# A change to a kernel

A Trainium2 kernel in raw Bass. Each change is traced through the code before it is run; then its result is given, and at the end why.

## The inputs

From the reference program:

~~~python
kernel_name = 'mk_decoder_preln_d2_seqx_r8_1dfb91'
~~~

The reference program's inputs, by name, type and shape:

~~~text
x: float32 [8, 128, 128]
ctx_1024: float32 [8, 128, 128]
mask_Bx1xSxS2_ik1: int32 [8, 1, 128, 128]
L0_attn_W_in: float32 [128, 128]
L0_attn_W_val: float32 [128, 128]
L0_attn_W_q: float32 [128, 128]
L0_attn_W_mix: float32 [4, 128]
L0_attn_W_rout: float32 [128, 128]
L0_attn_W_up: float32 [128, 128]
L0_attn_W_gate: float32 [128, 128]
L0_attn_W_down: float32 [128, 128]
L0_attn_logit_decay: float32 [4, 32]
L0_attn_initial_state: float32 [4, 32]
L0_xattn_Wq: float32 [128, 128]
L0_xattn_bq: float32 [128]
L0_xattn_Wk: float32 [128, 128]
L0_xattn_bk: float32 [128]
L0_xattn_Wv: float32 [128, 128]
L0_xattn_bv: float32 [128]
L0_xattn_Wo: float32 [128, 128]
L0_xattn_bo: float32 [128]
L0_ffn_router_w: float32 [16, 128]
L0_ffn_bias: float32 [16]
L0_ffn_gate_w: float32 [16, 128, 128]
L0_ffn_up_w: float32 [16, 128, 128]
L0_ffn_down_w: float32 [16, 128, 128]
L0_ffn_sh_gate_w: float32 [128, 256]
L0_ffn_sh_up_w: float32 [128, 256]
L0_ffn_sh_down_w: float32 [256, 128]
L1_attn_lt_w_in: float32 [384, 128]
L1_attn_lt_b_in: float32 [384]
L1_attn_lt_w_out: float32 [128, 128]
L1_attn_lt_b_out: float32 [128]
L1_attn_st_w_in: float32 [384, 128]
L1_attn_st_b_in: float32 [384]
L1_attn_st_w_out: float32 [128, 128]
L1_attn_st_b_out: float32 [128]
L1_attn_protos: float32 [8, 128]
L1_attn_fus_w: float32 [128, 256]
L1_attn_fus_b: float32 [128]
L1_ffn_centroids: float32 [8, 128]
L1_ffn_W1: float32 [8, 128, 512]
L1_ffn_b1: float32 [8, 512]
L1_ffn_W2: float32 [8, 512, 128]
L1_ffn_b2: float32 [8, 128]
~~~

## The kernel

This version passes the check below. Parts that the changes do not touch are left out, as marked.

~~~python
from contextlib import ExitStack
import concourse.bass as bass
from concourse import mybir
F32 = mybir.dt.float32
F16 = mybir.dt.float16
BF16 = mybir.dt.bfloat16
I32 = mybir.dt.int32
ALU = mybir.AluOpType
ACT = mybir.ActivationFunctionType
X = mybir.AxisListType.X
B, S, D = 8, 128, 128
H, HD = 16, 8
G, J = 4, 4
SLOT = 32
SPLIT_ROWS = 24
BITS = 6
MAX_SCALE = 256.0
# ... lines 18 to 24 stand in the diff
HALF = 4
SEGS = 8
PAD = 8
SENTINEL, TAKEN = -3e38, 3e38
class Pair:
    def __init__(self, kind, i, n, norm):
        self.kind, self.i, self.n, self.norm = kind, i, n, norm
def one(ap):
    return ap.rearrange("p a n -> p (a n)")
def program(nc, A, out):
    ctx = ExitStack()
    with ctx:
        def sb(name, shape, dt=F32):
            return ctx.enter_context(nc.sbuf_tensor(name, shape, dt))
        def pb(name, cols):
            return ctx.enter_context(nc.psum_tensor(name, [128, cols], F32))
# ... lines 41 to 56 stand in the diff
        ones_f = sb("ones_f", [128, 128])
        ones_h = sb("ones_h", [2, 128], F16)
        rope = sb("rope", [128, 512])
        small = sb("small", [128, 24 + 2 * BITS * SEGS])
        wa = sb("wa", [128, 7 * D + NS])
        decay_in = sb("decay_in", [128, 2])
        wb = sb("wb", [128, 6 * D])
        wd = sb("wd", [128, 10 * D + SEGS])
# ... lines 65 to 71 left out
        b2_sb = sb("b2_sb", [E1, D])
# ... lines 73 to 79 left out
        mix_rep = sb("mix_rep", [128, B, D])
        ctxT = sb("ctxT", [128, 2, S])
        ctx_tok = sb("ctx_tok", [128, 2, D])
        mask_in = sb("mask_in", [128, 2, S], I32)
        qkv = sb("qkv", [128, 2, 3 * D])
        rope_c = sb("rope_c", [128, 2, 2 * D])
        rope_s = sb("rope_s", [128, 2, 2 * D])
# ... lines 87 to 100 left out
        ao = sb("ao", [128, 2, D])
        aoT = sb("aoT", [128, 2, 2, S])
        longT = sb("longT", [128, 2, S])
        short = sb("short", [128, 2, D])
        shortT = sb("shortT", [128, 2, S])
        lone = sb("lone", [128, 2, 2])
        lone_x = sb("lone_x", [128, 2, D])
# ... lines 108 to 110 left out
        seg_cnt = sb("seg_cnt", [128, 2, SEGS])
        seg_code = sb("seg_code", [128, 2, 2 * BITS, SEGS])
        seg_bits = sb("seg_bits", [128, 2, 2 * BITS])
# ... lines 114 to 120 stand in the diff
        grp = sb("grp", [128, B, 4])
        cmp_a = sb("cmp_a", [128, B * 4, 4])
        cmp_b = sb("cmp_b", [128, B * 4, 4])
# ... lines 124 to 142 left out
        bk4, bk5, bk6, bk7 = (pb(f"bk{n}", 512) for n in (4, 5, 6, 7))
        bk7h = bk7[:, :].bitcast(F16)
        bank_a, bank_b = sc[0][:, 0:512], sc[0][:, 512:1024]
        bank_c, bank_d = sc[1][:, 0:512], sc[1][:, 512:1024]
# ... lines 147 to 159 stand in the diff
        qk_ps, v_ps, rope_m, rope_rd, qkv_sb, v_sb = (
            sem(n) for n in ("qk_ps", "v_ps", "rope_m", "rope_rd", "qkv_sb", "v_sb"))
        u_hi, u_lo, u_stack_ps, u_qkT, u_s, u_max, u_mhi, u_m, u_qm_ps, u_qmT = (
            sem("u_" + n) for n in ("hi", "lo", "stack_ps", "qkT", "s", "max", "mhi", "m", "qm_ps", "qmT"))
        u_st, u_exp, u_phi_a, u_phi_d, u_plo_d, u_plo_p, u_vhi, u_vlo, u_av, u_rsum, u_norm, u_ao = (
            sem("u_" + n) for n in ("st", "exp", "phi_a", "phi_d", "plo_d", "plo_p", "vhi", "vlo", "av", "rsum",
                                    "norm", "ao"))
        aoT_ps, aoT_sb, o_ps = (sem(n) for n in ("aoT_ps", "aoT_sb", "o_ps"))
        d_seg_ps, d_onehot, d_bits_m, d_bits, d_cnt_ps, d_long_ps, d_long, d_short_ps, d_lx, d_short, d_shT_ps, d_shT, e_mask, e_q, e_any = (
            sem(n) for n in ("d_seg_ps", "d_onehot", "d_bits_m", "d_bits", "d_cnt_ps", "d_long_ps", "d_long",
                             "d_short_ps", "d_lx", "d_short", "d_shT_ps", "d_shT", "e_mask", "e_q", "e_any"))
        r_ps, r_low, r_exp, r_step, gT_ps, gT_sb, b2_ps, b2_add = (
            sem(n) for n in ("r_ps", "r_low", "r_exp", "r_step", "gT_ps", "gT_sb", "b2_ps", "b2_add"))
        c_gu, c_silu, c_act, c_y, c_acc = (sem("c_" + n) for n in ("gu", "silu", "act", "y", "acc"))
        f_h, f_gelu, f_y, f_acc = (sem("f_" + n) for n in ("h", "gelu", "y", "acc"))
        XN_B, XN_C, XN_D, XN_F = 8, 16, 24, 40
        XT_B, XT_C, XT_D, XT_F = 2, 6, 8, 12
        LN_B, LN_C, LN_D, LN_F = 2, 6, 8, 16
# ... lines 178 to 180 left out
        OUT_D = 6
        def cross(i):
            return Pair("cross", i, 2 * i, None)
        def long(j):
            first = isinstance(j, int) and j == 0
            return Pair("long", j, UNITS_D if first else UNITS_D - 2 + 6 * j, 0 if first else 2 * j - 1)
        def segment(j):
            first = isinstance(j, int) and j == 0
            return Pair("segment", j, UNITS_D + 2 if first else UNITS_D + 6 * j, None)
        def given(j):
            last = isinstance(j, int) and j == B // 2 - 1
            return Pair("given", j, UNITS_D + 22 if last else UNITS_D + 8 + 6 * j, 7 if last else 2 * j + 2)
        def stacks_of(p):
            return (q_seg, k_seg, SPLIT_ROWS + BITS) if p.kind == "segment" else (q_stack, k_stack, SPLIT_ROWS)
        def parts(p, s):
            if p.kind == "given":
                return xn[:, 2 + s, :], ctx_tok[:, s, :], ctx_tok[:, s, :]
            return qkv[:, s, 0:D], qkv[:, s, D:2 * D], qkv[:, s, 2 * D:]
        def attention_b(engine, stage):
            stage(cross(0), None, None)
            stage(cross(1), cross(0), None)
            with engine.Fori(1, B // 2 - 1) as i:
                stage(cross(i + 1), cross(i), cross(i - 1))
            last = B // 2 - 1
            stage(None, cross(last), cross(last - 1))
            stage(None, None, cross(last))
        def attention_de(engine, stage):
            stage(long(0), None, None)
            stage(segment(0), long(0), None)
            stage(long(1), segment(0), long(0))
            stage(segment(1), long(1), segment(0))
            with engine.Fori(1, B // 2 - 1) as j:
                stage(given(j - 1), segment(j), long(j), late=segment(j - 1))
                stage(long(j + 1), given(j - 1), segment(j))
                stage(segment(j + 1), long(j + 1), given(j - 1))
            last = B // 2 - 1
            stage(given(last - 1), segment(last), long(last), late=segment(last - 1))
            stage(None, given(last - 1), segment(last))
            stage(given(last), None, given(last - 1), late=segment(last))
            stage(None, given(last), None)
            stage(None, None, given(last))
        B_QK, B_V, B_O = 0, 512, 640
        B_LT, B_ST, B_STO, B_FUS = 768, 1152, 1536, 1664
        def seq(b):
            return one(x_all[:, bass.ds(b, 1), :]) if not isinstance(b, int) else x_all[:, b, :]
        block = ctx.enter_context(nc.Block())
        @block.sync
        def _(sp):
            sp.dma_start(x_all[:, :, :], A["x"].rearrange("b s d -> s b d")).then_inc(ld_x, 16)
            sp.dma_start(ident[:, :], A["ident"]).then_inc(ld_const, 16)
# ... lines 231 to 271 left out
            sp.wait_ge(f_acc, 2 * E1)
            sp.dma_start(out.rearrange("b s d -> s b d"), x_all[:, :, :]).then_inc(stored, 16)
# ... lines 274 to 281 stand in the diff
            pool.memset(v_split[:, :, :, 2 * HD:], 1.0)
            pool.memset(ranked[:, :, E0:], SENTINEL)
# ... lines 284 to 286 left out
            pool.wait_ge(ready, 2)
            pool.memset(k_stack[:, :, :].rearrange("p s (h c) -> p s h c", c=SLOT)[:, :, :, 24:26], MAX_SCALE)\
# ... lines 289 to 299 stand in the diff
                        pool.wait_ge(u_vhi, p.n + s + 1)
                        pool.tensor_tensor(v_split[:, s, :, HD:2 * HD], heads(v), v_split[:, s, :, 0:HD],
                                           ALU.subtract).then_inc(u_vlo, 1)
                if r:
                    q_all, k_all, _ = stacks_of(r)
                    for s in range(2):
                        qq, kk, _ = parts(r, s)
                        qs = q_all[:, s, :].rearrange("p (h c) -> p h c", c=SLOT)
                        ks = k_all[:, s, :].rearrange("p (h c) -> p h c", c=SLOT)
                        pool.wait_ge(u_hi, r.n + s + 1)
# ... lines 310 to 316 stand in the diff
                act.wait_ge(xnT_ps, count)
                act.activation(dst, src, ACT.Copy).then_inc(xnT_sb, 1)
            evac_xT(xnT_all[:, 0:512], bk4[:, :], 1)
            evac_xT(xnT_all[:, 512:1024], bk5[:, :], 2)
# ... lines 321 to 327 left out
            for k, (dst, banks) in enumerate(((cand, (bank_c, bank_d)), (local_gate, (bk4[:, :], bk5[:, :])))):
                for h in range(2):
                    act.wait_ge(a_proj, 3 + 2 * k + h)
                    act.activation(dst[:, h * 512:(h + 1) * 512], banks[h], ACT.Silu).then_inc(a_silu, 1)
# ... lines 332 to 335 left out
            def exps(n, s):
                for half in range(2):
                    act.wait_ge(u_st, 2 * n + half + 1)
                    act.activation(probs[:, s, half, :], sc[half][:, :], ACT.Exp, scale=HD ** -0.5).then_inc(u_exp, 1)
# ... lines 340 to 342 left out
            def inputs(r):
                for s in range(2):
                    if r.kind != "given" and not (isinstance(r.n, int) and r.n == 0):
                        act.wait_ge(u_vlo, r.n)
                    if r.kind == "cross":
                        act.wait_ge(v_ps, r.n + s + 1)
                        act.activation(qkv[:, s, 2 * D:], bk6[:, 384:512], ACT.Copy).then_inc(v_sb, 1)
                    elif r.kind != "given":
                        act.wait_ge(qk_ps, 8 + 4 * r.i + (2 if r.kind == "segment" else 0) + s + 1)
                        act.activation(qkv[:, s, :], bk5[:, 0:384], ACT.Copy).then_inc(qkv_sb, 1)
# ... lines 353 to 359 left out
            def evac_ao(count, kind):
                act.wait_ge(aoT_ps, count + 1)
                act.activation(aoT[:, kind, :, :].rearrange("p s t -> p (s t)"), bk4[:, 256:512], ACT.Copy)\
                   .then_inc(aoT_sb, 1)
            def outputs(q):
                if q.kind == "cross":
                    evac_ao(q.i, 0)
                elif q.kind == "long":
                    evac_ao(AO_D + 2 * q.i, 0)
                elif q.kind == "segment":
                    evac_ao(AO_D + 2 * q.i + 1, 1)
            def stage(r, p, q, late=None):
                if q:
                    exps(q.n, 0)
                if late:
                    act.wait_ge(d_long_ps, late.i + 1)
                    act.activation(longT[:, :, :].rearrange("p s t -> p (s t)"), bk5[:, 0:256], ACT.Identity,
# ... lines 377 to 382 left out
                if late:
                    act.wait_ge(d_shT_ps, late.i + 1)
                    act.activation(shortT[:, :, :].rearrange("p s t -> p (s t)"), bk5[:, 256:512], ACT.Copy)\
# ... lines 386 to 392 left out
                if r and r.kind in ("cross", "long"):
                    evac_xT(xnT[:, :], bk4[:, 0:256], (XT_B if r.kind == "cross" else XT_D) + r.i + 1)
# ... lines 395 to 401 left out
            evac_xT(xnT_all[:, 0:512], bk4[:, :], XT_C + 1)
            evac_xT(xnT_all[:, 512:1024], bk5[:, :], XT_C + 2)
            act.wait_ge(r_low, 1)
            act.activation(sg[:, :, :], sg[:, :, :], ACT.Exp, scale=-1.0)\
# ... lines 406 to 417 left out
            evac_xT(xnT_all[:, 0:512], bk4[:, :], XT_F + 1)
            evac_xT(xnT_all[:, 512:1024], bk5[:, :], XT_F + 2)
            act.wait_ge(r_low, 2)
            act.activation(sg[:, :, 0:E1], sg[:, :, 0:E1], ACT.Exp, scale=-1.0)\
# ... lines 422 to 431 left out
            with act.Fori(0, E1 // 2) as p:
                for k in range(4):
# ... lines 434 to 449 stand in the diff
            for b in range(B):
                if b % HALF == 0:
                    pe.wait_ge(xnT_sb, b // HALF + 1)
                mm = pe.matmul(bk6[:, NS * b:NS * b + NS], xnT_all[:, b * S:(b + 1) * S], wa[:, 7 * D:],
# ... lines 454 to 462 left out
            project(bk4[:, :], "gate", 0)
            project(bk5[:, :], "gate", 1)
# ... lines 465 to 471 left out
            for b in range(B):
                mm = pe.transpose((bk6, bk7)[b // HALF][:, b % HALF * 128:b % HALF * 128 + 128],
                                  mix_rep[:, b, :], ident[:, :])
            mm.then_inc(a_mixT, 1)
            for h in range(2):
# ... lines 477 to 479 left out
                for b in range(HALF):
                    t = slice(h * 512 + b * 128, h * 512 + b * 128 + 128)
                    dst = (bk4, bk5)[h][:, b * 128:(b + 1) * 128]
                    pe.matmul(dst, states[:, t], W["rout"], start=True, stop=False)
                    mm = pe.matmul(dst, local_gate[:, t], W["down"], start=False, stop=True)
                mm.then_inc(a_out, 1)
            def stack_T(p, q, s):
# ... lines 487 to 490 left out
                elif q:
                    pe.wait_ge(u_qmT, q.n + 2)
                if s == 0 and p.kind == "segment":
# ... lines 494 to 501 left out
            def mask_pass(dst, s, swap):
                wide = dst.rearrange("p (g q) -> p g q", g=G)
# ... lines 504 to 520 left out
            def scores(p, q, s):
                n = p.n + s
                rows = SPLIT_ROWS + BITS if p.kind == "segment" else SPLIT_ROWS
                pe.wait_ge(u_qkT, n + 1)
                for half in range(2):
                    if s == 1:
                        pe.wait_ge(u_max, 2 * n - 1 + half)
                    elif q:
                        pe.wait_ge(u_exp, 2 * q.n + 3 + half)
                    heads(s, half, rows, lambda r, g: qkT[r, s, g, :], lambda r, g: qkT[r, s, 4 + g, :],
                          p.kind == "given", False).then_inc(u_s, 1)
# ... lines 532 to 540 left out
            def scores_T(q, s):
                n = q.n + s
                pe.wait_ge(u_qmT, n + 1)
                for half in range(2):
                    if s == 1:
                        pe.wait_ge(u_exp, 2 * n - 1 + half)
                    heads(s, half, SLOT, lambda r, g: qkT[r, s, 4 + g, :], lambda r, g: qmT[r, s, g, :],
                          q.kind == "given", True).then_inc(u_st, 1)
            def values(n, s):
                pe.wait_ge(u_vlo, n + 1)
                if s == 1:
                    pe.wait_ge(u_norm, n)
# ... lines 553 to 562 left out
                            mm = pe.matmul(AV[:, h, :], p_lo[:, s, half, c], v_split[:, s, h, :],
                                           start=False, stop=True)
# ... lines 565 to 578 stand in the diff
                    for s in range(2):
                        if s == 1:
                            pe.wait_ge(rope_rd, r.n + 1)
                        add_bias(bk5[:, :], B_QK, 512)
                        out_q = bk5[:, :].rearrange("p (a b c) -> p a b c", a=2, b=2)
                        for k, lhs in enumerate((xnT[:, s * S:(s + 1) * S], ctxT[:, s, :])):
                            mm = pe.matmul(out_q[:, :, k, :], lhs,
                                           wb[:, 2 * k * D:2 * (k + 1) * D].rearrange("p (a c) -> p a c", a=2),
                                           start=False, stop=True, skip_group_check=True)
# ... lines 588 to 593 stand in the diff
                elif r.kind in ("long", "segment"):
                    at, bias, count = (0, B_LT, 4 * r.i) if r.kind == "long" else (3, B_ST, 4 * r.i + 2)
                    pe.wait_ge(xnT_sb, XT_D + r.i + 1)
                    for s in range(2):
                        if s == 1:
                            pe.wait_ge(qkv_sb, count + s)
# ... lines 600 to 609 stand in the diff
                for s in range(2):
                    mm = pe.matmul(bk6[:, 400 + 8 * s:408 + 8 * s], ones_f[:, :], onehot[:, s, :],
                                   start=True, stop=True)
                mm.then_inc(d_cnt_ps, 1)
            def outputs(r, q, late):
                if q.kind == "given":
                    return
                if late:
                    pe.wait_ge(x_done, OUT_D + late.i + 1)
                for s in range(2):
                    pe.wait_ge(u_ao, q.n + s + 1)
                    mm = pe.transpose(bk4[:, 256 + 128 * s:384 + 128 * s], ao[:, s, :], ident[:, :])
                mm.then_inc(aoT_ps, 1)
                if q.kind == "cross":
# ... lines 624 to 626 left out
                    for s in range(2):
                        add_bias(bk5[:, 128 * s:128 * s + 128], B_O, 128)
                        mm = pe.matmul(bk5[:, 128 * s:128 * s + 128], aoT[:, 0, s, :], wb[:, 5 * D:], start=False,
                                       stop=True, skip_group_check=True)
                    mm.then_inc(o_ps, 1)
            def late_projections(late, p):
# ... lines 633 to 635 left out
                pe.matmul(bk5[:, 0:256], wd[:, 6 * D:7 * D], aoT[:, 0, :, :].rearrange("p s t -> p (s t)"),
                          start=True, stop=True).then_inc(d_long_ps, 1)
                for s in range(2):
                    dst = bk4[:, 128 * s:128 * s + 128]
                    add_bias(dst, B_STO, 128)
                    mm = pe.matmul(dst, aoT[:, 1, s, :], wd[:, 7 * D:8 * D], start=False, stop=True,
                                   skip_group_check=True)
                mm.then_inc(d_short_ps, 1)
            def late_transposes(late):
                pe.wait_ge(d_short, late.i + 1)
                pe.wait_ge(d_long, late.i + 1)
                for s in range(2):
                    mm = pe.transpose(bk5[:, 256 + 128 * s:384 + 128 * s], short[:, s, :], ident[:, :])
                mm.then_inc(d_shT_ps, 1)
            def late_fusion(late):
                pe.wait_ge(d_shT, late.i + 1)
                for s in range(2):
                    dst = bk4[:, 128 * s:128 * s + 128]
                    add_bias(dst, B_FUS, 128)
                    pe.matmul(dst, longT[:, s, :], wd[:, 8 * D:9 * D], start=False, stop=False,
                              skip_group_check=True)
                    mm = pe.matmul(dst, shortT[:, s, :], wd[:, 9 * D:10 * D], start=False, stop=True,
                                   skip_group_check=True)
                mm.then_inc(o_ps, 1)
# ... lines 660 to 665 stand in the diff
                    stack_T(p, q, 0)
                if q:
# ... lines 668 to 670 left out
                if p:
                    if p.kind == "given":
# ... lines 673 to 687 left out
                    inputs(r, q)
                if p:
# ... lines 690 to 703 stand in the diff
                mm = pe.matmul(bk6[:, E0 * b:E0 * (b + 1)], xnT_all[:, b * S:(b + 1) * S], r_w[:, 0:E0],
                               start=True, stop=True)
# ... lines 706 to 713 left out
            def down(n, k, first):
                slot, h = k // 2, k % 2
                pe.wait_ge(c_act, n + 1)
                if not first:
                    pe.wait_ge(c_acc, n - 1)
                for b in range(HALF):
                    mm = pe.matmul((bk4, bk5)[h][:, b * 128:(b + 1) * 128], gated[:, h, b * 128:(b + 1) * 128],
# ... lines 721 to 732 left out
            for k in range(4):
                down(last + k, k, False)
# ... lines 735 to 742 stand in the diff
                mm = pe.matmul(bk6[:, E1 * b:E1 * (b + 1)], xnT_all[:, b * S:(b + 1) * S], r_w[:, E0:],
                               start=True, stop=True)
# ... lines 745 to 754 left out
            def mixed(n, k, first):
                slot, h = k // 2, k % 2
                pe.wait_ge(f_gelu, 4 * n + 4)
                if not first:
                    pe.wait_ge(f_acc, n - 1)
                for b in range(HALF):
                    for fc in range(FC1):
                        mm = pe.matmul((bk4, bk5)[h][:, b * 128:(b + 1) * 128],
# ... lines 763 to 768 left out
            for b in range(B):
                mm = pe.transpose((bk6, bk7)[b // HALF][0:E1, b % HALF * 128:b % HALF * 128 + 128], gates1[:, b, :],
                                  ident[:, :])
                if b % HALF == HALF - 1:
                    mm.then_inc(gT_ps, 1)
            for h in range(2):
                pe.wait_ge(gT_sb, h + 1)
                for b in range(HALF):
# ... lines 777 to 788 left out
            for k in range(4):
                if k < 3:
                    hidden(E1 // 2 - 1, last + k + 1, k + 1)
# ... lines 792 to 838 stand in the diff
            dve.tensor_copy(bias_hi[:, :], bias_in[:, :]).then_inc(made, 1)
            dve.wait_ge(made, 1)
            dve.tensor_tensor(bias_lo[:, :], bias_in[:, :], bias_hi[:, :], ALU.subtract).then_inc(made, 1)
# ... lines 842 to 844 left out
            def step(op):
                steps[0] += 1
                op.then_inc(a_scan, 1)
                dve.wait_ge(a_scan, steps[0])
            step(dve.tensor_reduce(mix_m[:, :], mix, X, ALU.max))
            dve.wait_ge(made, 2)
            dve.tensor_scalar(bias_lo[:, :], bias_lo[:, :], ident[0:2, 1:2], None, ALU.mult).then_inc(made, 1)
            dve.wait_ge(made, 3)
            dve.scalar_tensor_tensor(bias[:, :], bias_hi[:, :], ident[0:2, 0:1], bias_lo[:, :], ALU.mult, ALU.add)\
               .then_inc(made, 1)
            dve.tensor_tensor(mix_e[:, :, :], mix, mix_m[:, :].unsqueeze(2).to_broadcast([128, B, NS]), ALU.subtract)\
               .then_inc(a_sub, 1)
            dve.wait_ge(a_exp, 1)
            step(dve.tensor_reduce(mix_m[:, :], mix_e[:, :, :], X, ALU.add))
            step(dve.reciprocal(mix_m[:, :], mix_m[:, :]))
            step(dve.tensor_tensor(mix_e[:, :, :], mix_e[:, :, :], mix_m[:, :].unsqueeze(2).to_broadcast([128, B, NS]),
                                   ALU.mult))
            for b in range(B):
                op = dve.tensor_copy(mix_rep[:, b, :].rearrange("p (n c) -> p n c", n=NS),
                                     mix_e[:, b, :].unsqueeze(2).to_broadcast([128, NS, D // NS]))
# ... lines 865 to 869 left out
            for b in range(B):
                t = slice(b * S, (b + 1) * S)
                dve.wait_ge(a_upd, b // HALF + 1)
                op = dve.tensor_tensor_scan(states[:, t], decay[:, 0:1].to_broadcast([128, S]), cand[:, t],
                                            decay_in[:, 1:2], ALU.mult, ALU.add)
            step(op)
# ... lines 876 to 889 left out
            for h in range(2):
                xs = x_all[:, HALF * h:HALF * (h + 1), :].rearrange("p b d -> p (b d)")
                dve.wait_ge(a_out, h + 1)
                dve.tensor_tensor(xs, (bk4, bk5)[h][:, :], xs, ALU.add).then_inc(x_done, 1)
            dve.wait_ge(x_done, 2)
# ... lines 895 to 903 left out
            def maxima(p, s):
# ... lines 905 to 914 left out
                dve.scalar_tensor_tensor(slots[:, :, :, top + 1], m, -1.0 / MAX_SCALE, slots[:, :, :, top],
                                         ALU.mult, ALU.subtract).then_inc(u_m, 1)
            def probs_parts(n, s):
# ... lines 918 to 920 left out
                dve.tensor_tensor(p_lo[:, s, 0, :], probs[:, s, 0, :], p_hi[:, s, 0, :], ALU.subtract)\
                   .then_inc(u_plo_d, 1)
            def normalise(n, s):
# ... lines 924 to 929 left out
                dve.tensor_tensor(av_l[:, s, :, :], AV[:, :, HD:2 * HD], wide, ALU.mult).then_inc(u_norm, 1)
                dve.wait_ge(u_norm, n + 1)
                dve.tensor_tensor(heads_of(ao[:, s, :]), av_h[:, s, :, :], av_l[:, s, :, :], ALU.add).then_inc(u_ao, 1)
            def rotate(p):
                for s in range(2):
                    n = p.n + s
                    dve.wait_ge(qk_ps, n + 1)
                    dve.tensor_tensor(rope_c[:, s, :], bk5[:, 0:256], rope[:, 0:256], ALU.mult)
                    dve.tensor_tensor(rope_s[:, s, :], bk5[:, 256:512], rope[:, 256:512], ALU.mult).then_inc(rope_rd, 1)
                    dve.wait_ge(rope_rd, n + 1)
                    dve.tensor_tensor(qkv[:, s, 0:2 * D], rope_c[:, s, :], rope_s[:, s, :], ALU.add).then_inc(rope_m, 1)
            def inputs_segment(p):
# ... lines 942 to 946 left out
                dve.tensor_reduce(seg_m[:, :, 0], logits, X, ALU.max).then_inc(d_lx, 1)
                dve.wait_ge(d_lx, 9 * i + 1)
                dve.tensor_tensor(seg_c[:, :, :], logits, each(seg_m[:, :, 0]), ALU.is_equal).then_inc(d_lx, 1)
                dve.wait_ge(d_lx, 9 * i + 2)
                dve.tensor_tensor(seg_c[:, :, :], seg_c[:, :, :], falling, ALU.mult).then_inc(d_lx, 1)
                dve.wait_ge(d_lx, 9 * i + 3)
                dve.tensor_reduce(seg_m[:, :, 1], seg_c[:, :, :], X, ALU.max).then_inc(d_lx, 1)
                dve.wait_ge(d_lx, 9 * i + 4)
# ... lines 955 to 960 left out
                op.then_inc(d_lx, 1)
                dve.wait_ge(d_lx, 9 * i + 5)
                dve.tensor_reduce(seg_bits[:, :, :].rearrange("p s c -> p (s c)"),
                                  seg_code[:, :, :, :].rearrange("p s c e -> p (s c) e"), X, ALU.add).then_inc(d_bits_m, 1)
# ... lines 965 to 972 left out
            def counts(p):
# ... lines 974 to 976 left out
                dve.tensor_tensor(seg_cnt[:, :, :], in_each, onehot[:, :, :], ALU.mult).then_inc(d_lx, 1)
                dve.wait_ge(d_lx, 9 * i + 6)
                dve.tensor_reduce(seg_m[:, :, 2], seg_cnt[:, :, :], X, ALU.add).then_inc(d_lx, 1)
            def alone(p):
                i = p.i
                dve.wait_ge(d_lx, 9 * i + 7)
                dve.tensor_scalar(lone[:, :, 0], seg_m[:, :, 2], 1.0, None, ALU.is_equal)
                dve.tensor_scalar(lone[:, :, 1], seg_m[:, :, 2], 1.0, None, ALU.not_equal).then_inc(d_lx, 1)
                dve.wait_ge(d_lx, 9 * i + 8)
                for s in range(2):
                    op = dve.tensor_scalar(lone_x[:, s, :], xn[:, s, :], lone[:, s, 0:1], None, ALU.mult)
                op.then_inc(d_lx, 1)
            def inputs_given(p):
                i = p.i
                dve.wait_ge(ld_mask, 16 * i + 16)
                dve.tensor_scalar(masked[:, :, :], mask_in[:, :, :], 0, None, ALU.is_equal).then_inc(e_any, 1)
                dve.wait_ge(e_any, 3 * i + 1)
                dve.tensor_reduce(mask_any[:, :, 0], masked[:, :, :], X, ALU.min).then_inc(e_any, 1)
                dve.wait_ge(e_any, 3 * i + 2)
                dve.tensor_scalar(mask_any[:, :, 1], mask_any[:, :, 0], 0.0, None, ALU.is_equal).then_inc(e_any, 1)
                dve.wait_ge(e_any, 3 * i + 3)
                for s in range(2):
                    op = dve.tensor_scalar(mask_b[:, s, :], masked[:, s, :], mask_any[:, s, 1:2], -BIG, ALU.mult,
                                           ALU.mult)
                op.then_inc(e_mask, 1)
            def outputs(q):
                if q.kind == "cross":
                    dve.wait_ge(o_ps, q.i + 1)
                    dve.tensor_tensor(both(q.i), of_pair(bk5), both(q.i), ALU.add).then_inc(x_done, 1)
                elif q.kind == "given":
                    for s in range(2):
                        dve.wait_ge(u_ao, q.n + s + 1)
                        dve.tensor_tensor(seq(2 * q.i + s), ao[:, s, :], seq(2 * q.i + s), ALU.add).then_inc(x_end, 1)
            def both(i):
                return x_all[:, bass.ds(2 * i, 2), :] if not isinstance(i, int) else x_all[:, 2 * i:2 * i + 2, :]
            def of_pair(bank):
# ... lines 1013 to 1021 stand in the diff
                    dve.wait_ge(d_short_ps, late.i + 1)
                    for s in range(2):
                        op = dve.scalar_tensor_tensor(short[:, s, :], bk4[:, 128 * s:128 * s + 128], lone[:, s, 1:2],
                                                      lone_x[:, s, :], ALU.mult, ALU.add)
                    op.then_inc(d_short, 1)
                if p and p.kind == "segment":
                    if late:
                        dve.wait_ge(d_short, late.i + 1)
# ... lines 1030 to 1042 stand in the diff
                if q:
                    normalise(q.n + 1, 1)
                if p:
                    for s in range(2):
                        _, _, v = parts(p, s)
                        if p.kind == "cross":
                            dve.wait_ge(v_sb, p.n + s + 1)
                        dve.tensor_copy(v_split[:, s, :, 0:HD], heads_of(v)).then_inc(u_vhi, 1)
                if r and r.kind == "cross":
                    rotate(r)
                if r and r.kind == "segment":
                    inputs_segment(r)
# ... lines 1055 to 1063 stand in the diff
                        if r.kind == "cross":
                            dve.wait_ge(rope_m, r.n + s + 1)
                        elif r.kind == "given":
                            dve.wait_ge(xn_done, XN_D + 2 * r.norm + s + 1)
                        else:
                            dve.wait_ge(qkv_sb, 4 * r.i + (2 if r.kind == "segment" else 0) + s + 1)
# ... lines 1070 to 1072 left out
                    if r.kind == "segment":
                        segment_rows(r)
            dve.wait_ge(ready, 3)
            dve.wait_ge(made, 4)
# ... lines 1077 to 1085 stand in the diff
            def link(op):
                chain[0] += 1
                op.then_inc(chained, 1)
# ... lines 1089 to 1102 left out
            link(dve.tensor_scalar(sg[:, :, :], sg[:, :, :], 1.0, None, ALU.add))
            link(dve.reciprocal(sg[:, :, :], sg[:, :, :]))
            link(dve.tensor_tensor(sg_b[:, :, :], sg[:, :, :], r_bias[:, :].unsqueeze(1).to_broadcast([128, B, E0]),
                                   ALU.add))
            quad = sg_b[:, :, :].rearrange("p b (g c) -> p (b g) c", c=4)
            dve.tensor_tensor(pairs[:, :, 0:3], quad[:, :, 0:3], quad[:, :, 1:4], ALU.add)
            dve.tensor_tensor(pairs[:, :, 3:5], quad[:, :, 0:2], quad[:, :, 2:4], ALU.add)
            link(dve.tensor_tensor(pairs[:, :, 5:6], quad[:, :, 0:1], quad[:, :, 3:4], ALU.add))
# ... lines 1111 to 1121 left out
            link(dve.tensor_tensor(cmp_a[:, :, :], cmp_a[:, :, :], cmp_b[:, :, :], ALU.add))
            link(dve.tensor_reduce(g_rank[:, :, :].rearrange("p b g -> p (b g)"), cmp_a[:, :, :], X, ALU.add))
# ... lines 1124 to 1129 left out
            link(dve.tensor_scalar(g_sel[:, :, :], g_sel[:, :, :], -1.0, None, ALU.add))
            for b in range(B):
                sel = g_sel[:, b, :].unsqueeze(2).to_broadcast([128, 4, 4])
                r4 = ranked[:, b, 0:E0].rearrange("p (g c) -> p g c", c=4)
                op = dve.tensor_tensor(r4, r4, sel, ALU.add)
# ... lines 1135 to 1137 left out
            link(dve.tensor_reduce(wsum[:, :], sg[:, :, :], X, ALU.add))
            link(dve.tensor_scalar(wsum[:, :], wsum[:, :], 1e-20, None, ALU.add))
# ... lines 1140 to 1147 left out
            def add_experts(y, done, weights, e, n, k, first):
                dve.wait_ge(y, n + 1)
                if not first:
                    dve.wait_ge(done, n - 1)
                for b in range(HALF):
                    bb = HALF * (k % 2) + b
                    w = weights[:, e, bb:bb + 1] if isinstance(e, int) else one(weights[:, bass.ds(e, 1), bb:bb + 1])
                    op = dve.scalar_tensor_tensor(x_all[:, bb, :], (bk4, bk5)[k % 2][:, b * 128:(b + 1) * 128], w,
                                                  x_all[:, bb, :], ALU.mult, ALU.add)
# ... lines 1157 to 1169 left out
                if k < 2:
                    gate(last + k + 2, k + 2)
# ... lines 1172 to 1180 stand in the diff
            dve.wait_ge(r_exp, 2)
            s1 = sg[:, :, 0:E1]
            link(dve.tensor_scalar(s1, s1, 1.0, None, ALU.add))
# ... lines 1184 to 1186 left out
            link(dve.tensor_reduce(wsum[:, :], s1, X, ALU.add))
# ... lines 1188 to 1191 left out
            for h in range(2):
                xs = x_all[:, HALF * h:HALF * (h + 1), :].rearrange("p b d -> p (b d)")
                dve.wait_ge(b2_ps, h + 1)
                op = dve.tensor_tensor(xs, (bk6, bk7)[h][:, :], xs, ALU.add)
# ... lines 1196 to 1201 left out
def kernel(**inputs):
# ... lines 1203 to 1209 left out
    feature = np.arange(D)
# ... lines 1211 to 1218 left out
    gate = np.concatenate([a[R0 + "gate_w"], a[R0 + "sh_gate_w"].reshape(D, 2, 128).transpose(1, 0, 2)])
    up = np.concatenate([a[R0 + "up_w"], a[R0 + "sh_up_w"].reshape(D, 2, 128).transpose(1, 0, 2)])
    down = np.concatenate([a[R0 + "down_w"], a[R0 + "sh_down_w"].reshape(2, 128, D)])
    fus = T(L1 + "fus_w")
    arrays = {
# ... lines 1224 to 1227 left out
        "ident": np.eye(128, dtype=np.float32),
# ... lines 1229 to 1236 left out
        "wd": np.concatenate([T(L1 + "lt_w_in"), T(L1 + "st_w_in"), T(L1 + "lt_w_out"), T(L1 + "st_w_out"),
                              fus[:D], fus[D:], T(L1 + "protos")], axis=1),
# ... lines 1239 to 1246 left out
        "w1": np.concatenate([a[R1 + "W1"], a[R1 + "W2"].reshape(E1, FC1, 128, D).transpose(0, 2, 1, 3)
                              .reshape(E1, 128, FC1 * D), a[R1 + "b1"].reshape(E1, FC1, 128).transpose(0, 2, 1)], axis=2),
# ... lines 1249 to 1255 left out
    out = nc.dram_tensor("out", (B, S, D), F32, kind="ExternalOutput").ap()
    program(nc, args, out)
    return run(nc, [feed], core_ids=[0]).results[0]["out"]
~~~

## The check

Each version is built for the chip and then run in the instruction-level simulator with its race detector on. The run must end, and the outputs must be finite and agree with the reference within bounds. A version can fail by a data race, a semaphore race, a deadlock, NaN or inf, wrong values, a read of memory that it has not written, or a refusal by the build. The simulator fills memory that was never written with NaN and refuses most reads of bytes that still belong to an earlier tile.

## Change 1, to the kernel above

~~~diff
--- before.py
+++ after.py
@@ -18,7 +18,7 @@
 BIG = float(2 ** 100)
 EPS = 1e-5
 RSQRT_BITS = float(0x5F3759DF)
-LN_STEPS = 13
+LN_STEPS = 12
 NS = 4
 E0, E0ALL = 16, 18
 E1, FC1 = 8, 4
@@ -41,16 +41,16 @@
         def sem(name):
             return ctx.enter_context(nc.semaphore(name))
         x_all = sb("x_all", [128, B, D])
-        xn = sb("xn", [128, HALF, D])
+        xn = sb("xn", [128, B, D])
         xnT_all = sb("xnT_all", [128, B * S])
         xnT = sb("xnT", [128, 2 * S])
-        stats = sb("stats", [128, HALF, 6])
-        mv = sb("mv", [128, HALF, 2])
+        stats = sb("stats", [128, B, 6])
+        mv = sb("mv", [128, B, 2])
         ln_var = sb("ln_var", [128, HALF])
         guess = sb("guess", [128, HALF])
         newton = sb("newton", [128, HALF])
         halley = sb("halley", [128, HALF])
-        rstd = sb("rstd", [128, HALF])
+        rstd = sb("rstd", [128, B])
         ident = sb("ident", [128, 128])
         ident_h = sb("ident_h", [128, 128], F16)
         ident_b = sb("ident_b", [128, 128], BF16)
@@ -114,7 +114,7 @@
         masked = sb("masked", [128, 2, S])
         mask_any = sb("mask_any", [128, 2, 2])
         mask_b = sb("mask_b", [128, 2, S], BF16)
-        rstd_any = sb("rstd_any", [128, 2])
+        rstd_any = sb("rstd_any", [128, HALF])
         sg = sb("sg", [128, B, E0])
         sg_b = sb("sg_b", [128, B, E0])
         pairs = sb("pairs", [128, B * 4, 6])
@@ -147,13 +147,13 @@
         AV = bk6[:, 0:H * 17].rearrange("p (h c) -> p h c", c=17)
         ld_x, ld_wa, ld_wb, ld_const, ld_ctx_t, ld_ctx, ld_mask = (
             sem(n) for n in ("ld_x", "ld_wa", "ld_wb", "ld_const", "ld_ctx_t", "ld_ctx", "ld_mask"))
-        wait_held = sem("wait_held")
+        wait_held, wait_held_p = sem("wait_held"), sem("wait_held_p")
         ld_w0 = [sem("ld_w0a"), sem("ld_w0b")]
         ld_w1 = [sem("ld_w1a"), sem("ld_w1b")]
         stored = sem("stored")
         ready, made = sem("ready"), sem("made")
-        ln_step, xn_done, xnT_ps, xnT_sb, x_done, x_end = (
-            sem(n) for n in ("ln_step", "xn_done", "xnT_ps", "xnT_sb", "x_done", "x_end"))
+        ln_stats, ln_step, xn_done, xnT_ps, xnT_sb, x_done, x_end = (
+            sem(n) for n in ("ln_stats", "ln_step", "xn_done", "xnT_ps", "xnT_sb", "x_done", "x_end"))
         a_mix_ps, a_mix, a_mixT, a_sub, a_exp, a_proj, a_sig, a_silu, a_upd, a_scan, a_upg, a_qs, a_rs, a_read, a_out = (
             sem("a_" + n) for n in ("mix_ps", "mix", "mixT", "sub", "exp", "proj", "sig", "silu", "upd", "scan",
                                     "upg", "qs", "rs", "read", "out"))
@@ -274,8 +274,36 @@
             sp.wait_ge(stored, 16)
         @block.gpsimd
         def _(pool):
+            def rsqrt(group, count, at=0):
+                v, y, t, w = (a[:, 0:count] for a in (ln_var, guess, newton, halley))
+                taken = [0]
+                def step(op):
+                    taken[0] += 1
+                    op.then_inc(ln_step, 1)
+                    pool.wait_ge(ln_step, LN_STEPS * group + taken[0])
+                pool.wait_ge(ln_stats, 2 * group + 2)
+                pool.sem_inc(wait_held_p, 1)
+                step(pool.tensor_scalar(v, mv[:, at:at + count, 1], EPS, None, ALU.add))
+                pool.sem_inc(wait_held_p, 1)
+                step(pool.tensor_scalar(y.bitcast(I32), v.bitcast(I32), -0.5, RSQRT_BITS, ALU.mult, ALU.add))
+                step(pool.tensor_tensor(t, y, y, ALU.mult))
+                step(pool.tensor_tensor(w, v, t, ALU.mult))
+                pool.sem_inc(wait_held_p, 1)
+                step(pool.tensor_scalar(t, w, 0.375, -1.25, ALU.mult, ALU.add))
+                step(pool.tensor_tensor(t, t, w, ALU.mult))
+                pool.sem_inc(wait_held_p, 1)
+                step(pool.tensor_scalar(t, t, 1.875, None, ALU.add))
+                step(pool.tensor_tensor(y, t, y, ALU.mult))
+                step(pool.tensor_tensor(t, y, y, ALU.mult))
+                step(pool.tensor_tensor(w, v, t, ALU.mult))
+                pool.sem_inc(wait_held_p, 1)
+                step(pool.tensor_scalar(t, w, -0.5, 1.5, ALU.mult, ALU.add))
+                step(pool.tensor_tensor(rstd[:, at:at + count], y, t, ALU.mult))
+                assert taken[0] == LN_STEPS
             pool.memset(ones_f[:, :], 1.0).then_inc(ready, 1)
             pool.memset(ones_h[:, :], 1.0)
+            rsqrt(0, 4)
+            rsqrt(1, 4, at=4)
             pool.memset(q_stack[:, :, :], 0.0)
             pool.memset(q_seg[:, :, :], 0.0)
             pool.memset(k_stack[:, :, :], 0.0).then_inc(ready, 1)
@@ -289,11 +317,19 @@
                 .then_inc(ready, 1)
             heads = lambda a: a.rearrange("p (h c) -> p h c", c=HD)
             def stage(r, p, q, late=None):
+                if r and r.kind == "cross":
+                    rsqrt(LN_B + r.i, 2)
+                if r and r.kind == "long":
+                    rsqrt(LN_D + r.norm, 2)
                 if q:
                     for s in range(2):
                         pool.wait_ge(u_phi_d, q.n + s + 1)
                         pool.tensor_tensor(p_lo[:, s, 1, :], probs[:, s, 1, :], p_hi[:, s, 1, :], ALU.subtract)\
                             .then_inc(u_plo_p, 1)
+                if r and r.kind == "given":
+                    rsqrt(LN_D + r.norm, 2, at=2)
+                    pool.wait_ge(e_any, 3 * r.i + 3)
+                    pool.tensor_tensor(rstd_any[:, 2:4], rstd[:, 2:4], mask_any[:, :, 1], ALU.mult).then_inc(e_q, 1)
                 if p:
                     for s in range(2):
                         _, _, v = parts(p, s)
@@ -310,7 +346,11 @@
                         pool.tensor_tensor(qs[:, :, 16:24], heads(qq), qs[:, :, 0:8], ALU.subtract)
                         pool.tensor_tensor(ks[:, :, 8:16], heads(kk), ks[:, :, 0:8], ALU.subtract).then_inc(u_lo, 1)
             attention_b(pool, stage)
+            rsqrt(LN_C, 4)
+            rsqrt(LN_C + 1, 4, at=4)
             attention_de(pool, stage)
+            rsqrt(LN_F, 4)
+            rsqrt(LN_F + 1, 4, at=4)
         @block.scalar
         def _(act):
             def evac_xT(dst, src, count):
@@ -434,16 +474,16 @@
                     gelu(4 * p + k, k)
         @block.tensor
         def _(pe):
-            def transposes(dst, first, count, group):
+            def transposes(dst, first, count, at=0):
                 for k in range(count):
                     pe.wait_ge(xn_done, first + k + 1)
-                    mm = pe.transpose(dst[:, k * 128:(k + 1) * 128], xn[:, k, :], ident[:, :])
+                    mm = pe.transpose(dst[:, k * 128:(k + 1) * 128], xn[:, at + k, :], ident[:, :])
                 mm.then_inc(xnT_ps, 1)
             def add_bias(dst, at, width):
                 pe.matmul(dst, ones_h[:, :], bias[:, at:at + width], start=True, stop=True)
             pe.wait_ge(ld_const, 48)
-            transposes(bk4[:, :], 0, 4, 0)
-            transposes(bk5[:, :], 4, 4, 1)
+            transposes(bk4[:, :], 0, 4)
+            transposes(bk5[:, :], 4, 4, at=4)
             pe.wait_ge(ld_wa, 32)
             W = {name: wa[:, k * D:(k + 1) * D] for k, name in
                  enumerate(("in", "val", "gate", "q", "up", "rout", "down"))}
@@ -565,14 +605,12 @@
                 mm.then_inc(u_av, 1)
             def normed(r):
                 if r.kind == "cross":
-                    transposes(bk4[:, 0:256], XN_B + r.n, 2, None)
+                    transposes(bk4[:, 0:256], XN_B + r.n, 2)
                 if r.kind == "long":
                     if not isinstance(r.i, int):
                         pe.wait_ge(aoT_sb, AO_D + 2 * r.i - 1)
-                    transposes(bk4[:, 0:256], XN_D + 2 * r.norm, 2, None)
+                    transposes(bk4[:, 0:256], XN_D + 2 * r.norm, 2)
             def inputs(r, q):
-                if q and r.kind != "given":
-                    pe.wait_ge(u_norm, q.n + 2)
                 if r.kind == "cross":
                     pe.wait_ge(ld_ctx_t, 16 * r.i + 16)
                     pe.wait_ge(xnT_sb, XT_B + r.i + 1)
@@ -588,6 +626,8 @@
                         mm.then_inc(qk_ps, 1)
                         if s == 1:
                             pe.wait_ge(v_sb, r.n + 1)
+                        elif q:
+                            pe.wait_ge(u_norm, q.n + 2)
                         add_bias(bk6[:, 384:512], B_V, 128)
                         pe.matmul(bk6[:, 384:512], ctxT[:, s, :], wb[:, 4 * D:5 * D], start=False, stop=True,
                                   skip_group_check=True).then_inc(v_ps, 1)
@@ -600,10 +640,12 @@
                         add_bias(bk5[:, 0:384], bias, 384)
                         pe.matmul(bk5[:, 0:384], xnT[:, s * S:(s + 1) * S], wd[:, at * D:(at + 3) * D],
                                   start=False, stop=True, skip_group_check=True).then_inc(qk_ps, 1)
-                        if r.kind == "segment":
+                    if r.kind == "segment":
+                        if q:
+                            pe.wait_ge(u_norm, q.n + 2)
+                        for s in range(2):
                             mm = pe.matmul(bk6[:, 384 + 8 * s:392 + 8 * s], xnT[:, s * S:(s + 1) * S], wd[:, 10 * D:],
                                            start=True, stop=True)
-                    if r.kind == "segment":
                         mm.then_inc(d_seg_ps, 1)
             def segments(r):
                 pe.wait_ge(d_onehot, r.i + 1)
@@ -660,6 +702,8 @@
             def stage(r, p, q, late=None):
                 if q:
                     scores_T(q, 0)
+                if p and p.kind == "segment":
+                    segments(p)
                 if late:
                     late_projections(late, p)
                 if p:
@@ -690,14 +734,12 @@
                     stack_maxima(p, 1)
                 if q:
                     outputs(r, q, late)
-                if r and r.kind == "segment":
-                    segments(r)
             pe.wait_ge(ready, 3)
             pe.wait_ge(made, 4)
             pe.wait_ge(ld_wb, 7 * 16)
             attention_b(pe, stage)
-            transposes(bk4[:, :], XN_C, 4, None)
-            transposes(bk5[:, :], XN_C + 4, 4, None)
+            transposes(bk4[:, :], XN_C, 4)
+            transposes(bk5[:, :], XN_C + 4, 4, at=4)
             for b in range(B):
                 if b % HALF == 0:
                     pe.wait_ge(xnT_sb, XT_C + b // HALF + 1)
@@ -735,8 +777,8 @@
                 if k < 2:
                     gate_up(E0ALL // 2 - 1, last + k + 2, k + 2)
             attention_de(pe, stage)
-            transposes(bk4[:, :], XN_F, 4, None)
-            transposes(bk5[:, :], XN_F + 4, 4, None)
+            transposes(bk4[:, :], XN_F, 4)
+            transposes(bk5[:, :], XN_F + 4, 4, at=4)
             for b in range(B):
                 if b % HALF == 0:
                     pe.wait_ge(xnT_sb, XT_F + b // HALF + 1)
@@ -792,47 +834,26 @@
                 mixed(last + k, k, False)
         @block.vector
         def _(dve):
-            def norm(first, count, group, at=0, any_valid=None):
+            def norm_stats(first, count, group, at=0):
                 dve.sem_inc(wait_held, 1)
                 for k in range(count):
-                    op = dve.bn_stats(stats[:, k, :], seq(first + k))
-                op.then_inc(ln_step, 1)
-                dve.wait_ge(ln_step, LN_STEPS * group + 1)
+                    op = dve.bn_stats(stats[:, at + k, :], seq(first + k))
+                op.then_inc(ln_stats, 1)
+                dve.wait_ge(ln_stats, 2 * group + 1)
                 dve.sem_inc(wait_held, 1)
                 for k in range(count):
-                    op = dve.bn_aggr(mv[:, k, :], stats[:, k, :])
-                op.then_inc(ln_step, 1)
-                v, y, t, w = ln_var[:, 0:count], guess[:, 0:count], newton[:, 0:count], halley[:, 0:count]
-                scale = rstd
-                taken = [2]
-                def step(op):
-                    taken[0] += 1
-                    op.then_inc(ln_step, 1)
-                    dve.wait_ge(ln_step, LN_STEPS * group + taken[0])
-                dve.wait_ge(ln_step, LN_STEPS * group + 2)
-                step(dve.tensor_scalar(v, mv[:, 0:count, 1], EPS, None, ALU.add))
-                step(dve.tensor_scalar(y.bitcast(I32), v.bitcast(I32), -0.5, RSQRT_BITS, ALU.mult, ALU.add))
-                step(dve.tensor_tensor(t, y, y, ALU.mult))
-                step(dve.tensor_tensor(w, v, t, ALU.mult))
-                step(dve.tensor_scalar(t, w, 0.375, -1.25, ALU.mult, ALU.add))
-                step(dve.tensor_tensor(t, t, w, ALU.mult))
-                step(dve.scalar_tensor_tensor(y, t, 1.875, y, ALU.add, ALU.mult))
-                step(dve.tensor_tensor(t, y, y, ALU.mult))
-                step(dve.tensor_tensor(w, v, t, ALU.mult))
-                step(dve.tensor_scalar(t, w, -0.5, 1.5, ALU.mult, ALU.add))
-                step(dve.tensor_tensor(rstd[:, 0:count], y, t, ALU.mult))
-                assert taken[0] == LN_STEPS
-                if any_valid is not None:
-                    dve.tensor_tensor(rstd_any[:, :], rstd[:, 0:2], mask_any[:, :, 1], ALU.mult).then_inc(e_q, 1)
-                    dve.wait_ge(e_q, any_valid + 1)
-                    scale = rstd_any
+                    op = dve.bn_aggr(mv[:, at + k, :], stats[:, at + k, :])
+                op.then_inc(ln_stats, 1)
+            def norm_apply(first, count, group, at=0, scale=rstd):
+                dve.wait_ge(ln_step, LN_STEPS * group + LN_STEPS)
                 for k in range(count):
-                    dve.tensor_scalar(xn[:, at + k, :], seq(first + k), mv[:, k, 0:1], scale[:, k:k + 1],
-                                      ALU.subtract, ALU.mult).then_inc(xn_done, 1)
+                    dve.tensor_scalar(xn[:, at + k, :], seq(first + k), mv[:, at + k, 0:1],
+                                      scale[:, at + k:at + k + 1], ALU.subtract, ALU.mult).then_inc(xn_done, 1)
             dve.wait_ge(ld_x, 16)
-            norm(0, 4, 0)
-            dve.wait_ge(xnT_ps, 1)
-            norm(4, 4, 1)
+            norm_stats(0, 4, 0)
+            norm_stats(4, 4, 1, at=4)
+            norm_apply(0, 4, 0)
+            norm_apply(4, 4, 1, at=4)
             dve.wait_ge(ld_const, 48)
             dve.tensor_copy(ident_h[:, :], ident[:, :])
             dve.tensor_copy(ident_b[:, :], ident[:, :])
@@ -1013,9 +1034,9 @@
                 return bank[:, 0:256].rearrange("p (s d) -> p s d", s=2)
             def stage(r, p, q, late=None):
                 if r and r.kind == "cross":
-                    norm(r.n, 2, LN_B + r.i)
+                    norm_stats(r.n, 2, LN_B + r.i)
                 if r and r.kind == "long":
-                    norm(2 * r.i, 2, LN_D + r.norm)
+                    norm_stats(2 * r.i, 2, LN_D + r.norm)
                 if p and p.kind == "segment":
                     counts(p)
                 if late:
@@ -1030,13 +1051,25 @@
                     alone(p)
                 if q:
                     probs_parts(q.n, 0)
+                if r and r.kind == "cross":
+                    norm_apply(r.n, 2, LN_B + r.i)
+                if r and r.kind == "long":
+                    if p:
+                        dve.wait_ge(d_lx, 9 * r.i)
+                    norm_apply(2 * r.i, 2, LN_D + r.norm)
                 if p:
                     maxima(p, 0)
                 if late:
                     dve.wait_ge(o_ps, OUT_B + late.i + 1)
                     dve.tensor_tensor(both(late.i), of_pair(bk4), both(late.i), ALU.add).then_inc(x_done, 1)
+                if r and r.kind == "given":
+                    dve.wait_ge(x_done, OUT_D + r.i + 1)
+                    norm_stats(2 * r.i, 2, LN_D + r.norm, at=2)
                 if q:
                     probs_parts(q.n + 1, 1)
+                if r and r.kind == "given":
+                    inputs_given(r)
+                if q:
                     normalise(q.n, 0)
                 if p:
                     maxima(p, 1)
@@ -1055,9 +1088,8 @@
                 if q:
                     outputs(q)
                 if r and r.kind == "given":
-                    inputs_given(r)
-                    dve.wait_ge(x_done, OUT_D + r.i + 1)
-                    norm(2 * r.i, 2, LN_D + r.norm, at=2, any_valid=r.i)
+                    dve.wait_ge(e_q, r.i + 1)
+                    norm_apply(2 * r.i, 2, LN_D + r.norm, at=2, scale=rstd_any)
                     dve.wait_ge(ld_ctx, 16 * r.i + 16)
                 if r:
                     for s in range(2):
@@ -1077,9 +1109,10 @@
             dve.wait_ge(ld_wb, 7 * 16)
             attention_b(dve, stage)
             dve.wait_ge(x_done, 2 + B // 2)
-            norm(0, 4, LN_C)
-            dve.wait_ge(xnT_ps, XT_C + 1)
-            norm(4, 4, LN_C + 1)
+            norm_stats(0, 4, LN_C)
+            norm_stats(4, 4, LN_C + 1, at=4)
+            norm_apply(0, 4, LN_C)
+            norm_apply(4, 4, LN_C + 1, at=4)
             chain = [0]
             chained = rope_m
             CHAIN0 = 8
@@ -1172,9 +1205,10 @@
             dve.wait_ge(c_acc, 2 * E0ALL)
             attention_de(dve, stage)
             dve.wait_ge(x_end, B)
-            norm(0, 4, LN_F)
-            dve.wait_ge(xnT_ps, XT_F + 1)
-            norm(4, 4, LN_F + 1)
+            norm_stats(0, 4, LN_F)
+            norm_stats(4, 4, LN_F + 1, at=4)
+            norm_apply(0, 4, LN_F)
+            norm_apply(4, 4, LN_F + 1, at=4)
             dve.wait_ge(r_ps, 2)
             dve.tensor_scalar(sg[:, :, 0:E1], bk6[:, 0:B * E1].rearrange("p (b e) -> p b e", b=B), -88.0, None, ALU.max)\
                .then_inc(r_low, 1)
~~~

### Trace

1. Hunks in order.
- LN_STEPS 13 to 12.
- `xn`, `stats`, `mv`, `rstd` grow from HALF to B rows; `rstd_any` from 2 to 4 columns.
- New semaphores `wait_held_p`, `ln_stats`.
- gpsimd gets `rsqrt` and calls it at the start, in stages, and for LN_C and LN_F. It also writes `rstd_any` and increments `e_q`.
- tensor: `transposes` takes `at`; the `u_norm` wait in `inputs` moves to just before the bk6 writes; `segments` moves from the end of the r stage to near the start of the p stage.
- vector: `norm` splits into `norm_stats` and `norm_apply`; `inputs_given` moves up; two `xnT_ps` waits go.

2. Step count. `rsqrt` issues add, bit guess, y*y, v*t, 0.375 form, t*w, +1.875, t*y, y*y, v*t, -0.5 form, y*t: 12. That matches the assert and the `LN_STEPS * group + LN_STEPS` wait. The old `scalar_tensor_tensor` (t+1.875)*y is now two ops with the same value.

3. Legal on gpsimd? All operands (`mv`, `ln_var`, `rstd`, `mask_any`) are SBUF, so the no-PSUM rule in the Trainium skill's GPSIMD page is kept. The int32 guess is a `tensor_scalar` with immediates; that page says the ordinary elementwise path computes in fp32, as the trick needs. A rounding difference is far below the two refinements. Each dependent op waits on `ln_step`, which also meets that page's warning about consecutive Pool instructions.

4. Space: 2048 + 96 + 32 + 16 + 8 bytes per partition, about 2.2 KB. The total cannot be formed from the printed lines.

5. Group counting. Groups 0, 1, then B 2..5, C 6, 7, D 8..15, F 16, 17. D order in `attention_de`: long0 norm 0, long1 1, given0 2, long2 3, given1 4, long3 5, given2 6, given3 7. Consecutive on both engines. `ln_stats` rises by two per group, all from vector, so group 0's wait is 2 and group 17's is 36. Only gpsimd increments `ln_step`, ending at 216.

6. Can `mv` or `rstd` be overwritten while read? Groups 0 and 1 use rows 0..3 and 4..7. Group 2 `norm_stats` writes `mv[0:2]` after group 0's apply, which waited for `ln_step` 12, so gpsimd's read is over. gpsimd writes `rstd[0:2]` for group 2 only after `ln_stats` 6, incremented behind that apply on the in-order vector queue. The given groups use rows 2..3 with the same chain. The temporaries are shared, but each rsqrt waits out its last step. Closed.

7. `xn` without the `xnT_ps` waits. LN_C+1 writes `xn[4:8]`, last read by the initial bk5 transposes, long before. LN_F+1 writes rows last read by LN_C transposes, equally old. PE reads them with `at=4`. Closed.

8. Does `norm_apply` for long overwrite `xn[0:2]` before `alone` reads it? For long(1), p=segment(0): `alone(p)` stands earlier in the stage and brings `d_lx` to 9; the wait is 9*1. For long(2), segment(1) went through `alone` one stage before, giving 18 = 9*2. Long(0) has no p. Closed.

9. bk5 without the early `u_norm` wait. For cross, QK writes bk5 while vector may still be reading the previous `o_ps` result? PE first waits `xnT_sb`, which follows `xn_done` of this stage, and vector issues that after the previous stage's `outputs`. Long has the same chain through evac_xT, and the scalar queue has by then finished the preceding `shortT` read. For segment the `xnT_sb` wait is old, and the s=0 write must follow the scalar read of long's s=1. In the first trip, segment(0), q is None, so the passing version had no `u_norm` wait there either; the order came from p's own waits. With q present, `scores(p, q, 1)` would wait `u_max` from this stage's maxima, after vector saw both `qkv_sb`; its place relative to `inputs` is left out, but the p waits exist in every trip.

10. bk6. V at 384:512 for s=0 comes after `u_norm >= q.n + 2`, s=1 after `v_sb`. Segment logits wait the same `u_norm` before writing bk6. `segments(p)` in the next stage waits `d_onehot`, which follows vector's logits read, and vector's next bk6 read, `counts`, waits `d_cnt_ps`. The AV reads of the earlier q were covered by the logits' `u_norm` wait. `values(q.n, 0)` against `counts` has the same relation as before: it needs `p_lo`, which vector makes in `probs_parts` after `counts`; the exact waits before its first matmul are left out.

11. Cycle through the moved `segments`? Vector opens a stage with `counts(p)`, waiting on PE. PE reaches `segments` after `scores_T(q, 0)`, which waits `u_qmT q.n+1` of the previous stage. `d_onehot` also belongs to the previous stage. No cycle.

12. Cycle through `norm_apply`? It waits only on gpsimd and `d_lx`. gpsimd opens the stage with `rsqrt`, and its previous stage's last wait, `u_hi`, is for the previous r. Before it vector runs `probs_parts(q.n, 0)`, needing exps, which scalar does first in the stage; the lines that increment `u_phi_a` are left out but stand in the stage ahead of `evac_xT`. No printed cycle.

13. Given. Vector: `x_done` wait OUT_D + r.i + 1, with late.i = r.i just incremented (6 + j); then stats, `probs_parts(q.n+1, 1)`, `inputs_given`. gpsimd: both `u_plo_p`, then `rsqrt`, then the `e_any 3*i+3` wait, then `e_q`. Vector waits `e_q` only after normalise and outputs, whose `u_plo_p` inputs precede the rsqrt. No cycle.

14. Does early `inputs_given` overwrite `mask_b` in use? In the loop q is long. The hard stage is given(3) with q=given(2): PE's mask pass in `scores_T(q, 1)` still reads `mask_b`. `probs_parts(q.n+1, 1)` handles probs of that s: its DVE-written `p_hi` half 1 (`u_phi_d`) needs `u_exp` of half 1, hence `u_st` of both halves, hence the mask matmuls are finished. The wait itself is left out, but the data needs it. gpsimd's read of `mask_any` came before the previous `e_q`, which vector awaited.

15. `rstd_any[2:4]` is written by gpsimd before the apply reads `scale[:, 2:4]`. The next write comes after the next `e_any`, behind that apply.

16. Weighing. Every new edge found has its wait. The riskiest access is the `mask_b` rewrite with q=given(2), closed by `probs_parts(q.n + 1, 1)` ahead of `inputs_given(r)`; next is bk5 without `u_norm`, closed by `pe.wait_ge(xnT_sb, ...)` and p's waits. The residue lies in left-out lines and the unseen space total. The forecast is a pass.

Verdict before the run: it passes the check (chance of passing: 80 in 100).

### Result

The version passed the check.

## Why change 1 passed

A near version failed with a data race:

~~~text
RaceCondition: Single-core race (core 0)
WRITE(xn) without proper synchronization with prior op READ(xn) which is DVE instruction #542, but this WRITE is only synchronized with DVE instructions through #541.
Prior Instruction I-5630 : DVE TensorScalarPtr wait:S[d_lx]>=8 out=[dt.float32@lone_x_set:[[256, 128], [1, 128]]] in=[dt.float32@xn_set:[[1024, 128], [1, 128]], dt.float32@lone_set:[[4, 128], [1, 1]]] op0=AluOpType.mult reverse0=False op1=AluOpType.bypass reverse1=False apply_transpose=False is_tensor_scalar_addr=False is_scalar_tensor_tensor=False is_tensor_tensor_scan=False negate_second_output=False 
[cut]
~~~

From that version to this one:

~~~diff
--- before.py
+++ after.py
@@ -1055,4 +1055,6 @@
                     norm_apply(r.n, 2, LN_B + r.i)
                 if r and r.kind == "long":
+                    if p:
+                        dve.wait_ge(d_lx, 9 * r.i)
                     norm_apply(2 * r.i, 2, LN_D + r.norm)
                 if p:
~~~

The delicate place is the overwrite of `xn[:, 0:2, :]`. `alone(p)` reads `xn[:, s, :]` for a segment, and `norm_apply(2 * r.i, 2, LN_D + r.norm)` for `long` then writes the same rows.

For `long(1)`, the `ln_step` wait in `norm_apply` gives no proof that those reads are over. It shows that gpsimd finished `rsqrt`, whose input `ln_stats` was raised by `norm_stats` before `alone`.

The line that supplies the edge is `dve.wait_ge(d_lx, 9 * r.i)`. A segment raises `d_lx` nine times, the ninth on the second `lone_x` multiply. For `long(1)`, `p` is `segment(0)` and the wait is 9. For `long(2)`, `segment(1)` has brought the count to 18.

The near version lacks only that guarded wait. Its message names a `WRITE(xn)` against the read by I-5630, DVE instruction #542, which writes `lone_x` and waits `d_lx>=8`, so it belongs to segment 0. The write was ordered only through #541. The writer is not named, but the added wait stands only before the `long` apply, and the first such apply after segment 0's read is that of `long(1)`.

The deciding rule follows the message: the checker wants a wait or an explicit drain that proves the read complete between a DVE read and a later DVE write of the same bytes. The Vector page measures only read-after-write without a semaphore, so the simulator run settles nothing about this order on a chip.

The trace in hindsight. Step 8 decided it: it found the `xn` overwrite and counted 9 and 18 correctly, the place where the near version failed. Step 16 ranked the `mask_b` rewrite as riskiest instead, but no run shows that place failing.

Step 1 miscounts in "two `xnT_ps` waits go": the diff removes three, with counts `1`, `XT_C + 1` and `XT_F + 1`. The first stood before `norm(4, 4, 1)`, which wrote the old four rows of `xn` again; that write now goes to `xn[4:8]`, for the first time and with no earlier reader, so step 7's finding stands.

Step 11 is false in "Vector opens a stage with `counts(p)`": with `r` = `long(1)` and `p` = `segment(0)`, `norm_stats` comes first. It waits on nothing from that stage's tensor work, so the finding of no cycle stands.

Steps 9, 10, 12 and 14 rested partly on left-out lines, and step 4 could form no total. The pass settles these for the build and simulator only.

To carry over. When a normalisation is split and its apply moves behind another reader of the same buffer on the same engine, check that a wait reaches that reader's last increment; a wait on a helper engine that started earlier does not show it.
